# A change to a kernel

A Trainium2 kernel in raw Bass. Each change is traced through the code before it is run; then its result is given, and at the end why.

## The inputs

The reference program's inputs, by name, type and shape:

~~~text
x: float32 [16, 128, 256]
itok_B_0_6: int32 [16]
L0_cond_W: float32 [256, 256]
L0_cond_A: float32 [8, 16, 256]
L0_cond_Bm: float32 [8, 256, 16]
L0_cond_scalings: float32 [8]
L0_ffn_gate_w: float32 [32, 256]
L0_ffn_Wg: float32 [32, 256, 96]
L0_ffn_Wu: float32 [32, 256, 96]
L0_ffn_Wd: float32 [32, 96, 256]
L0_ffn_cWg: float32 [16, 256, 128]
L0_ffn_cWu: float32 [16, 256, 128]
L0_ffn_cWd: float32 [16, 128, 256]
~~~

## The kernel

This version passes the check below. Parts that the changes do not touch are left out, as marked.

~~~python
from contextlib import ExitStack
import concourse.bass as bass
from concourse import mybir
F32 = mybir.dt.float32
F32R = mybir.dt.float32r
F16 = mybir.dt.float16
BF16 = mybir.dt.bfloat16
I32 = mybir.dt.int32
U32 = mybir.dt.uint32
# ... lines 10 to 15 stand in the diff
SMALL_SCALE = 0.05
UNROLL = 4
SIGMOID_FLOOR = -87.4
def moe_kernel(nc, x_blocks, x_rows, adapter_index, cond_w, cond_a, cond_b, scalings, gate,
               large_up, small_up, large_down, small_down, cond_rank, out):
    GROUPS, _, KC, _ = x_blocks.shape
    BLOCKS = GROUPS * UNROLL
    D = KC * P
    TOKENS = BLOCKS * P
    EXPERTS = gate.shape[2]
    CHUNKS = small_down.shape[1]
    INTER = large_down.shape[0]
    CINTER = small_down.shape[0]
    HID = INTER + CINTER
    RANK = cond_rank
    ADAPTERS = P // RANK
    TILES = (TOKENS * TOP_K + EXPERTS * (P - 1)) // P
    ITERS = -(-TILES // UNROLL)
    SPLIT_FIRST = CHUNKS * 5 // 8
    POOL_SPLITS = SPLIT_FIRST - 4
    LAST = TILES - (ITERS - 1) * UNROLL
# ... lines 37 to 51 stand in the diff
        def sem(name):
            return ctx.enter_context(nc.semaphore(name))
        bank = [ctx.enter_context(nc.psum_tensor(f"bank{i}", [P, 512], F32)) for i in range(8)]
# ... lines 55 to 62 stand in the diff
        w_low = sb("w_low", [P, CHUNKS, KC, 2 * CINTER], F32R)
        with ExitStack() as early:
            def sb_early(name, shape, dt=F32):
                return early.enter_context(nc.sbuf_tensor(name, shape, dt))
# ... lines 67 to 78 left out
            index_c = sb_early("index_c", [P, BLOCKS])
            adapter_scale = sb_early("adapter_scale", [P, BLOCKS])
# ... lines 81 to 86 stand in the diff
            wanted = sb_early("wanted", [P, UNROLL, 8])
            chosen = sb_early("chosen", [P, EXPERTS, UNROLL], BF16)
            chosen_sum = sb_early("chosen_sum", [P, EXPERTS, UNROLL], BF16)
            chosen_before = sb_early("chosen_before", [P, GROUPS + 1, EXPERTS], BF16)
            keyed = sb_early("keyed", [P, UNROLL, EXPERTS])
            group_key = sb_early("group_key", [P, UNROLL, EXPERTS])
            top_key = sb_early("top_key", [P, UNROLL, 8])
            key_int = sb_early("key_int", [P, 2, UNROLL, TOP_K], I32)
        with ExitStack() as late:
            def sb_late(name, shape, dt=F32):
# ... lines 97 to 104 stand in the diff
            tile_end = sb_late("tile_end", [P, EXPERTS])
            slot_base = sb_late("slot_base", [P, EXPERTS])
            key = sb_late("key", [P, BLOCKS, EXPERTS])
            key_base = sb_late("key_base", [P, EXPERTS])
            top_slot = sb_late("top_slot", [P, BLOCKS, 8])
            slot_int = sb_late("slot_int", [P, 2, BLOCKS, TOP_K], I32)
# ... lines 111 to 132 stand in the diff
        tile_expert = sb("tile_expert", [P, 1])
# ... lines 134 to 144 stand in the diff
        silu_g = sb("silu_g", [P, 2, HID])
        hidden = sb("hidden", [P, 2, HID])
# ... lines 147 to 149 left out
        small_down_loaded = sem("small_down_loaded")
        small_up_loaded = sem("small_up_loaded")
# ... lines 152 to 158 stand in the diff
        constants_made = sem("constants_made")
        x_loaded = [sem(f"x_loaded{g}") for g in range(GROUPS)]
        xa_ready = sem("xa_ready")
        xa_scaled = sem("xa_scaled")
        hT_ready = sem("hT_ready")
# ... lines 164 to 181 stand in the diff
        counts_ready = sem("counts_ready")
        vec = sem("vec")
        tile_hots = sem("tile_hots")
        hots_used = sem("hots_used")
        table_ready = sem("table_ready")
        tile_expert_ready = sem("tile_expert_ready")
        expert_row_ready = sem("expert_row_ready")
        expert_table_ready = sem("expert_table_ready")
# ... lines 190 to 196 stand in the diff
        silu_ready = sem("silu_ready")
        hidden_ready = sem("hidden_ready")
        hiddenT_ready = sem("hiddenT_ready")
        hiddenT_copied = sem("hiddenT_copied")
# ... lines 201 to 208 stand in the diff
        positions = bank[6][:, 0:EXPERTS * UNROLL].rearrange("p (e u) -> p e u", u=UNROLL)
        def ahead(j, last, before_last):
            left = (LAST if last else UNROLL + LAST if before_last else COLUMNS) - j
            return left > 2
        block = ctx.enter_context(nc.Block())
        @block.sync
        def _(sp):
            def load_x(g):
                sp.dma_start(xT[:, g, :, :], x_blocks[g]).then_inc(x_loaded[g], 16)
            sp.dma_start(w_a[:, :, :], cond_a).then_inc(small_loaded, 16)
            load_x(0)
            sp.dma_start(w_cond[:, :, :], cond_w).then_inc(small_loaded, 16)
            sp.dma_start(index_sb[:, :], adapter_index).then_inc(small_loaded, 16)
            sp.dma_start(scaling_sb[:, :], scalings).then_inc(small_loaded, 16)
            sp.dma_start(w_b[:, :], cond_b).then_inc(small_loaded, 16)
            sp.dma_start(w_gate[:, :, :], gate).then_inc(small_loaded, 16)
# ... lines 225 to 263 stand in the diff
                      allow_small_or_imprecise_dtypes=True).then_inc(iotas_made, 1)
            pool.iota(iota_row[:, :], [[1, P]], base=0, channel_multiplier=0,
                      allow_small_or_imprecise_dtypes=True).then_inc(iotas_made, 1)
            pool.iota(iota_half[:, :], [[1, P]], base=0, channel_multiplier=0,
                      allow_small_or_imprecise_dtypes=True).then_inc(iotas_made, 1)
            pool.iota(token_value[:, :], [[P, BLOCKS]], base=1, channel_multiplier=1,
# ... lines 270 to 277 stand in the diff
            pool.memset(reset_e[:, :, 0:1], 0.0).then_inc(constants_made, 1)
            pool.memset(reset_b[:, :, 1:UNROLL], 1.0).then_inc(constants_made, 1)
            pool.memset(reset_b[:, :, 0:1], 0.0).then_inc(constants_made, 1)
# ... lines 281 to 286 stand in the diff
                for k in range(TOP_K - POOL_HOTS, TOP_K):
                    ins = pool.tensor_scalar(row_hot[:, b, k, :], iota_half[:, :], slot_row[:, b, k:k + 1],
                                             token_value[:, b:b + 1], ALU.is_equal, ALU.mult)
# ... lines 290 to 302 stand in the diff
                    .then_inc(low_by_pool, 1)
# ... lines 304 to 338 stand in the diff
            act.wait_ge(small_up_loaded, 16)
            act.wait_ge(rows_placed, GROUPS)
# ... lines 341 to 384 stand in the diff
            def chain(ins):
                steps[0] += 1
                ins.then_inc(vec, 1)
                dve.wait_ge(vec, steps[0])
            dve.wait_ge(iotas_made, 6)
# ... lines 390 to 403 left out
            def scale_xa(g):
                dve.wait_ge(xa_ready, g + 1)
                dve.tensor_tensor(xa[:, :, :], bank[0][:, :].rearrange("p (u t) -> p u t", u=UNROLL),
# ... lines 407 to 416 stand in the diff
                    ins.then_inc(route_step, 1)
# ... lines 418 to 423 stand in the diff
                dve.sem_inc(vector_turns, 1)
                for j in range(UNROLL):
                    last = dve.max(top8[:, j, :], score[:, j, 0:EXPERTS])
                link(last)
                link(dve.tensor_copy(wanted[:, :, 0:TOP_K], top8[:, :, 0:TOP_K]))
                dve.sem_inc(vector_turns, 1)
# ... lines 430 to 437 stand in the diff
                                            flat(chosen[:, :, :]), 0.0, ALU.mult, ALU.add))
                dve.tensor_tensor(chosen_before[:, bass.ds(g + 1, 1), :].rearrange("p o e -> p (o e)"),
# ... lines 440 to 445 stand in the diff
                    done[0] += 1
                    ins.then_inc(place_step, 1)
                    dve.wait_ge(place_step, g * PLACE_STEPS + done[0])
                blocks = bass.ds(g * UNROLL, UNROLL)
                dve.wait_ge(positions_ready, g + 1)
# ... lines 451 to 457 stand in the diff
                dve.tensor_copy(key[:, blocks, :], group_key[:, :, :])
                link(last)
                link(dve.tensor_copy(key_int[:, 0, :, :], top_key[:, :, 0:TOP_K]))
                link(dve.tensor_scalar(key_int[:, 1, :, :], key_int[:, 0, :, :], P - 1, None, ALU.bitwise_and))
                dve.tensor_copy(slot_row[:, blocks, :], key_int[:, 1, :, :]).then_inc(rows_placed, 1)
                assert done[0] == PLACE_STEPS
                dve.wait_ge(rows_placed, g + 1)
                for j in range(UNROLL):
                    b = bass.ds(g * UNROLL + j, 1)
                    for k in range(TOP_K - POOL_HOTS):
                        ins = dve.tensor_scalar(row_hot[:, b, k, :].rearrange("p o t -> p (o t)"), iota_half[:, :],
                                                slot_row[:, b, k:k + 1].rearrange("p o k -> p (o k)"),
# ... lines 470 to 481 stand in the diff
            chain(dve.tensor_scalar(tiles_int[:, 1, :], tiles_int[:, 0, :], 7, None, ALU.arith_shift_right))
            chain(dve.tensor_copy(expert_tiles[:, :], tiles_int[:, 1, :]))
# ... lines 484 to 496 left out
            def make_tile_hots(r, first=False):
                for s in range(RING):
# ... lines 499 to 501 left out
                    dve.tensor_tensor(tile_hot[:, s, :, :],
                                      iota_half[:, 0:COLUMNS].unsqueeze(1).broadcast_to([P, TOP_K, COLUMNS]),
                                      slot_tile[:, b, :].rearrange("p o k -> p (o k)").unsqueeze(2)
                                      .broadcast_to([P, TOP_K, COLUMNS]), ALU.is_equal).then_inc(tile_hots, 1)
# ... lines 506 to 508 left out
            chain(dve.tensor_scalar(past[:, :], tile_end[:, :], part_index[:, 0:1], None, ALU.is_le))
# ... lines 510 to 519 stand in the diff
                    .then_inc(low_by_vector, 1)
# ... lines 521 to 523 left out
            row = bank[1][0:1, 0:COLUMNS + UNROLL].rearrange("p (i u) -> p i u", u=UNROLL)
            dve.tensor_copy(expert_table[0:1, :, 0:UNROLL], row[:, 0:ITERS, :])
# ... lines 526 to 542 stand in the diff
            for c in range(SPLIT_FIRST, CHUNKS):
                make_low(c)
            def split_low(t, j):
                dve.wait_ge(high_made, t + 1)
                dve.tensor_tensor(tileT_low[:, j % 2, :, :], tileT[:, j % 2, :, :],
                                  tileT_high[:, j % 2, :, :].bitcast(F32), ALU.subtract).then_inc(low_made, 1)
            def copy_tileT(t, j, first=False):
                dve.wait_ge(tileT_ready, t + 1)
# ... lines 551 to 554 left out
            def multiply(t, j, first=False):
# ... lines 556 to 558 left out
                dve.tensor_tensor(hidden[:, j % 2, :], silu_g[:, j % 2, :], bank[2 + j % 2][:, HID:2 * HID],
                                  ALU.mult).then_inc(hidden_ready, 1)
            def copy_hiddenT(t, j, first=False):
                dve.wait_ge(hiddenT_ready, t + 1)
                if not first:
# ... lines 564 to 570 stand in the diff
                    if ahead(j, last, before_last):
                        copy_tileT(t + 2, j + 2)
# ... lines 573 to 625 stand in the diff
            pe.wait_ge(constants_made, 11)
            def project_a(g):
                for c in range(KC):
                    last = pe.matmul(bank[0][:, :], w_a[:, c, :],
                                     xT[:, bass.ds(g, 1), c, :].rearrange("p o t -> p (o t)"),
                                     start=c == 0, stop=c == KC - 1)
                last.then_inc(xa_ready, 1)
            def dense(g):
                if g:
                    pe.wait_ge(hT_copied, KC * g)
# ... lines 636 to 640 left out
            def project_b(g):
                pe.wait_ge(xa_scaled, g + 1)
                for o in range(KC):
                    pe.matmul(bank[1 + o][:, :], w_b[:, o * P:(o + 1) * P],
                              xa[:, :, :].rearrange("p u t -> p (u t)"), start=False, stop=True)\
                        .then_inc(hT_ready, 1)
            def finish_group(g, first=False):
                pe.wait_ge(hT_copied, KC * (g + 1))
                for j in range(UNROLL):
# ... lines 650 to 653 left out
                    for c in range(KC):
# ... lines 655 to 661 stand in the diff
                last.then_inc(logits_ready, 1)
            def place(g):
                pe.wait_ge(chosen_ready, g + 1)
                if g:
                    pe.wait_ge(positions_read, g)
                pe.matmul(positions, ones[:, :],
                          chosen_before[:, g, :].unsqueeze(2).broadcast_to([P, EXPERTS, UNROLL]),
                          start=True, stop=False)
                pe.matmul(positions, ones[:, :], chosen_sum[:, :, :], start=False, stop=False)
                pe.matmul(positions, not_earlier[:, :], chosen[:, :, :], start=False, stop=True)\
                    .then_inc(positions_ready, 1)
# ... lines 673 to 684 left out
            place(GROUPS - 2)
            finish_group(GROUPS - 1)
# ... lines 687 to 694 stand in the diff
                for s in range(RING):
# ... lines 696 to 712 stand in the diff
                last.then_inc(tileT_ready, 1)
            def load_expert(t):
                _, experts = nc.values_load_multi_w_load_instructions(
                    expert_table[0:1, t // UNROLL, t % UNROLL:t % UNROLL + 1], engines=[PE_ENGINE],
                    min_val=0, max_val=EXPERTS - 1, skip_runtime_bounds_check_because="the table is clamped to it")
                return experts[0], experts[0] // 2
# ... lines 719 to 744 left out
            def down(t, expert):
# ... lines 746 to 748 left out
                if t >= 2:
                    pe.wait_ge(down_copied, t - 1)
# ... lines 751 to 755 left out
            pe.wait_ge(expert_table_ready, 1)
            now, coming = load_expert(0), load_expert(1)
            pe.wait_ge(small_down_scaled, 1)
            pe.wait_ge(weights_loaded, 16 * (BLOCKS + 1))
# ... lines 760 to 763 left out
            pe.wait_ge(low_by_vector, CHUNKS - POOL_SPLITS)
# ... lines 765 to 779 left out
def layout(x, itok, W, A, Bm, scalings, gate_w, Wg, Wu, Wd, cWg, cWu, cWd):
    import numpy as np
    blocks, rows, d = x.shape
    kc = d // P
    experts, rank = A.shape[0], A.shape[1]
    def split_rows(w):
        return w.reshape(kc, P, w.shape[-1]).transpose(1, 0, 2)
    def up(g, u):
        w = np.concatenate([g, u], axis=2)
# ... lines 789 to 795 stand in the diff
        "cond_b": Bm.transpose(0, 2, 1).reshape(experts * rank, d),
        "scalings": np.repeat(scalings, rank)[:, None],
# ... lines 798 to 819 left out
~~~

## The check

Each version is built for the chip and then run in the instruction-level simulator with its race detector on. The run must end, and the outputs must be finite and agree with the reference within bounds. A version can fail by a data race, a semaphore race, a deadlock, NaN or inf, wrong values, a read of memory that it has not written, or a refusal by the build. The simulator fills memory that was never written with NaN and refuses most reads of bytes that still belong to an earlier tile. The race detector takes semaphore waits and drains, with what follows from them, as order. Queue order serves between TensorE's matmuls and transposes, except in the row-tile case below; on another engine it does not order a compute instruction's write after an earlier compute instruction's read, whatever the distance. It also counts as data races, when nothing orders them, two engines on one PSUM bank and 32-partition quadrant, reads included; two matmuls from different row tiles of one tiling mode into one bank and quadrant; and two Pool instructions in which different Q7 cores both read or both write the same 16 partitions, the cores being counted from each operand's start partition. A wait on an engine's compute instruction covers its earlier compute instructions. Most reads of SBUF or PSUM bytes last written under another tensor's name are refused, padding included.

## Change 1, to the kernel above

~~~diff
--- before.py
+++ after.py
@@ -10,6 +10,7 @@
 ALU = mybir.AluOpType
 ACT = mybir.ActivationFunctionType
 PE_ENGINE = mybir.EngineType.PE
+ACT_ENGINE = mybir.EngineType.Activation
 AX_X = mybir.AxisListType.X
 P = 128
 TOP_K = 4
@@ -37,15 +38,19 @@
     COLUMNS = ITERS * UNROLL
     POOL_HOTS = 3
     RING = 4
+    ROW = D + EXPERTS
+    H_RING, H_AHEAD = 2 * UNROLL, UNROLL + 1
+    SUMS = 2
+    PIECES = 4
     KEY_STEP = 2 * TOKENS
     FILLER, TAKEN = -1.0, -2.0
     BLOCK_EXPERTS, BLOCK_CHUNKS = EXPERTS // BLOCKS, CHUNKS // BLOCKS
-    ROUTE_STEPS = 7
+    ROUTE_STEPS = 8
+    WEIGH_STEPS = 3
     PLACE_STEPS = 5
     assert KEY_STEP * (EXPERTS + 1) < 1 << 24 and EXPERTS == 2 * CHUNKS and COLUMNS <= P - UNROLL and CINTER == P
-    h_dram = nc.dram_tensor("h_rows", [TOKENS, D], F32).ap()
-    SPARE = 2 * UNROLL
-    y_dram = nc.dram_tensor("y_rows", [TOP_K * TOKENS + SPARE * P, D], F32).ap()
+    h_dram = nc.dram_tensor("h_rows", [TOKENS, ROW], F32).ap()
+    sum_dram = [nc.dram_tensor(f"sum{i}", [TOKENS + P, D], F32).ap() for i in range(SUMS)]
     with ExitStack() as ctx:
         def sb(name, shape, dt=F32):
             return ctx.enter_context(nc.sbuf_tensor(name, shape, dt))
@@ -55,8 +60,7 @@
         w_large_up = sb("w_large_up", [P, EXPERTS, KC, 2 * INTER])
         w_large_down = sb("w_large_down", [INTER, EXPERTS, D])
         w_small_down = sb("w_small_down", [P, CHUNKS, D])
-        BACK = CHUNKS * KC * 2 * CINTER // (TOP_K * D)
-        with nc.sbuf_tensor("y_back", [P, BACK, TOP_K, D], F32) as y_back:
+        with nc.sbuf_tensor("sum_back1", [P, BLOCKS * D], F32) as sum_back1:
             pass
         with nc.sbuf_tensor("w_small_up", [P, CHUNKS, KC, 2 * CINTER], F32) as w_small_up:
             pass
@@ -81,6 +85,11 @@
             xa = sb_early("xa", [P, UNROLL, P])
             hT = sb_early("hT", [P, KC, UNROLL, P])
             exp_neg = sb_early("exp_neg", [P, UNROLL, EXPERTS])
+            shifted = sb_early("shifted", [P, UNROLL, EXPERTS])
+            probs = sb_early("probs", [P, UNROLL, EXPERTS])
+            picked = sb_early("picked", [P, UNROLL, EXPERTS])
+            sums = sb_early("sums", [P, 3, UNROLL])
+            chosen_rows = sb_early("chosen_rows", [P, UNROLL, EXPERTS])
             score = sb_early("score", [P, UNROLL, EXPERTS + 8 - TOP_K])
             marked = sb_early("marked", [P, UNROLL, EXPERTS + 8 - TOP_K])
             top8 = sb_early("top8", [P, UNROLL, 8])
@@ -97,8 +106,9 @@
                 return late.enter_context(nc.sbuf_tensor(name, shape, dt))
             sb_late("place_of_early", [P, SPLIT_FIRST, KC, 2 * CINTER])
             iota_half = sb_late("iota_half", [P, P], F16)
-            empty_value = sb_late("empty_value", [P, COLUMNS])
-            zeros = sb_late("zeros", [P, TOP_K * COLUMNS], F16)
+            empty_value = sb_late("empty_value", [P, 1])
+            zeros = sb_late("zeros", [P, P], F16)
+            zero_rows = sb_late("zero_rows", [P, D])
             expert_key = sb_late("expert_key", [P, EXPERTS])
             tiles_int = sb_late("tiles_int", [P, 2, EXPERTS], I32)
             expert_tiles = sb_late("expert_tiles", [P, EXPERTS])
@@ -111,22 +121,14 @@
             tile_hot = sb_late("tile_hot", [P, RING, TOP_K, COLUMNS], F16)
             past = sb_late("past", [P, EXPERTS])
             empty = sb_late("empty", [P, COLUMNS])
-            ranked = sb_late("ranked", [P, TOP_K, COLUMNS])
             target = sb_late("target", [P, COLUMNS])
         w_high = sb("w_high", [P, CHUNKS, KC, 2 * CINTER], F32R)
         with nc.sbuf_tensor("xT", [P, GROUPS, KC, UNROLL * P], F32) as xT:
             pass
-        with nc.sbuf_tensor("rank", [P, BLOCKS, EXPERTS], F32) as rank,\
-                nc.sbuf_tensor("picked", [P, BLOCKS, EXPERTS], F32) as picked:
-            pass
-        x_sb = sb("x_sb", [P, BLOCKS, D])
+        sum_back0 = sb("sum_back0", [P, BLOCKS * D])
         part_index = sb("part_index", [P, 1])
         identity = sb("identity", [P, P])
         reset_e = sb("reset_e", [P, UNROLL, EXPERTS])
-        chosen_rows = sb("chosen_rows", [P, BLOCKS, EXPERTS])
-        probs = sb("probs", [P, BLOCKS, EXPERTS])
-        sums = sb("sums", [P, 5, BLOCKS])
-        route_weight = sb("route_weight", [P, TOP_K, BLOCKS])
         slot_row = sb("slot_row", [P, BLOCKS, TOP_K])
         slot_tile = sb("slot_tile", [P, BLOCKS, TOP_K], F16)
         token_value = sb("token_value", [P, BLOCKS])
@@ -134,11 +136,12 @@
         expert_table = sb("expert_table", [1, ITERS, 2 * UNROLL], I32)
         scatter_table = sb("scatter_table", [P, COLUMNS], I32)
         gather_table = sb("gather_table", [P, COLUMNS], I32)
-        h_sb = sb("h_sb", [P, UNROLL, D])
-        y_sb = h_sb
+        with nc.sbuf_tensor("h_sb", [P, H_RING, ROW], F32) as h_sb:
+            pass
+        h_tile = sb("h_tile", [P, H_RING, ROW])
         with nc.sbuf_tensor("row_hot", [P, BLOCKS, TOP_K, P], F16) as row_hot:
             pass
-        h_tile = sb("h_tile", [P, UNROLL, D])
+        y_sb = sb("y_sb", [P, UNROLL, D])
         tileT = sb("tileT", [P, 2, KC, P])
         tileT_high = sb("tileT_high", [P, 2, KC, P], F32R)
         tileT_low = sb("tileT_low", [P, 2, KC, P], F32R)
@@ -152,7 +155,9 @@
         w_high_made = sem("w_high_made")
         low_by_pool = sem("low_by_pool")
         low_by_vector = sem("low_by_vector")
-        weighed = sem("weighed")
+        zero_rows_made = sem("zero_rows_made")
+        sums_cleared = sem("sums_cleared")
+        pieces_loaded = [sem(f"pieces_loaded{n}") for n in range(PIECES)]
         high_made = sem("high_made")
         low_made = sem("low_made")
         iotas_made = sem("iotas_made")
@@ -164,18 +169,20 @@
         hT_copied = sem("hT_copied")
         rows_ready = sem("rows_ready")
         rows_copied = sem("rows_copied")
+        weights_put = sem("weights_put")
         h_stored = [sem(f"h_stored{j}") for j in range(UNROLL)]
         logits_ready = sem("logits_ready")
         route_step = sem("route_step")
         clamped_ready = sem("clamped_ready")
-        logits_copied = sem("logits_copied")
         shifted_ready = sem("shifted_ready")
         exp_ready = sem("exp_ready")
         probs_ready = sem("probs_ready")
+        probs_read = sem("probs_read")
         chosen_ready = sem("chosen_ready")
         positions_ready = sem("positions_ready")
         positions_read = sem("positions_read")
         place_step = sem("place_step")
+        weigh_step = sem("weigh_step")
         rows_placed = sem("rows_placed")
         pool_row_hots = sem("pool_row_hots")
         vector_row_hots = sem("vector_row_hots")
@@ -190,7 +197,7 @@
         tables_written = sem("tables_written")
         small_down_scaled = sem("small_down_scaled")
         vector_turns = sem("vector_turns")
-        gathered = [sem(f"gathered{j}") for j in range(UNROLL)]
+        gathered = [sem(f"gathered{j}") for j in range(H_RING)]
         tileT_ready = sem("tileT_ready")
         tileT_copied = sem("tileT_copied")
         up_ready = sem("up_ready")
@@ -201,8 +208,6 @@
         down_ready = sem("down_ready")
         down_copied = sem("down_copied")
         scattered = [sem(f"scattered{j}") for j in range(UNROLL)]
-        x_rows_loaded = sem("x_rows_loaded")
-        y_loaded = [sem(f"y_loaded{j}") for j in range(BACK)]
         out_ready = sem("out_ready")
         out_stored = sem("out_stored")
         logits = bank[5][:, 0:UNROLL * EXPERTS].rearrange("p (u e) -> p u e", u=UNROLL)
@@ -225,39 +230,44 @@
             for g in range(1, GROUPS):
                 load_x(g)
             sp.dma_start(w_large_down[:, :, :], large_down).then_inc(weights_loaded, 16)
-            def store_h(b, j):
+            def store_h(g, half, j):
+                b = (g * 2 + half) * UNROLL + j
                 sp.wait_ge(rows_copied, b + 1)
-                sp.dma_start(h_dram[bass.ds(b * P, P), :], h_sb[:, j, :]).then_inc(h_stored[j], 16)
+                sp.wait_ge(weights_put, g * 2 + half + 1)
+                sp.dma_start(h_dram[bass.ds(b * P, P), :], h_sb[:, half * UNROLL + j, :]).then_inc(h_stored[j], 16)
             def load_weights(b):
                 e = bass.ds(b * BLOCK_EXPERTS, BLOCK_EXPERTS)
                 sp.dma_start(w_large_up[:, e], large_up[:, e]).then_inc(weights_loaded, 16)
                 c = bass.ds(b * BLOCK_CHUNKS, BLOCK_CHUNKS)
                 sp.dma_start(w_small_down[:, c], small_down[:, c]).then_inc(small_down_loaded, 16)
-            with sp.Fori(0, GROUPS) as g:
-                for j in range(UNROLL):
-                    b = g * UNROLL + j
-                    load_weights(b)
-                    store_h(b, j)
+            with sp.Fori(0, GROUPS // 2) as g:
+                for half in range(2):
+                    for j in range(UNROLL):
+                        load_weights((g * 2 + half) * UNROLL + j)
+                    for j in range(UNROLL):
+                        store_h(g, half, j)
             sp.dma_start(w_small_up[:, :, :, :], small_up).then_inc(small_up_loaded, 16)
-            sp.wait_ge(weighed, 1)
-            with sp.Fori(0, BLOCKS) as b:
-                sp.wait_ge(tileT_ready, b + 2 * UNROLL)
-                sp.dma_start(x_sb[:, bass.ds(b, 1), :], x_rows[:, bass.ds(b, 1), :]).then_inc(x_rows_loaded, 16)
+            sp.dma_start(sum_dram[0][0:TOKENS, :], x_rows).then_inc(sums_cleared, 16)
+            sp.wait_ge(zero_rows_made, 1)
+            for b in range(BLOCKS):
+                sp.dma_start(sum_dram[1][b * P:(b + 1) * P, :], zero_rows[:, :]).then_inc(sums_cleared, 16)
+            for n in range(SUMS):
+                sp.dma_start(sum_dram[n][TOKENS:, :], zero_rows[:, :]).then_inc(sums_cleared, 16)
             for j in range(UNROLL):
                 sp.wait_ge(scattered[j], 16 * (ITERS if j < LAST else ITERS - 1))
-            y_view = y_dram[0:TOP_K * TOKENS, :].rearrange("(k b p) d -> b p k d", k=TOP_K, p=P)
-            def load_y(b, j):
-                sp.dma_start(y_back[:, j, :, :], y_view[b]).then_inc(y_loaded[j], 16)
-            def store_out(b):
-                sp.wait_ge(out_ready, b + 1)
-                sp.dma_start(out[b], x_sb[:, b, :]).then_inc(out_stored, 16)
-            for j in range(BACK):
-                load_y(j, j)
-            for b in range(BLOCKS):
-                store_out(b)
-                if b + BACK < BLOCKS:
-                    load_y(b + BACK, b % BACK)
-            sp.wait_ge(out_stored, 16 * BLOCKS)
+            RUN = BLOCKS * D // PIECES
+            back = [sum_back0, sum_back1]
+            rows = [s[0:TOKENS, :].rearrange("(p i) d -> p (i d)", p=P) for s in sum_dram]
+            out_rows = out.rearrange("b p d -> (b p d)").rearrange("(p r) -> p r", p=P)
+            for n in range(PIECES):
+                for i in range(SUMS):
+                    sp.dma_start(back[i][:, n * RUN:(n + 1) * RUN], rows[i][:, n * RUN:(n + 1) * RUN])\
+                        .then_inc(pieces_loaded[n], 16)
+            for n in range(PIECES):
+                sp.wait_ge(out_ready, n + 1)
+                sp.dma_start(out_rows[:, n * RUN:(n + 1) * RUN], sum_back0[:, n * RUN:(n + 1) * RUN])\
+                    .then_inc(out_stored, 16)
+            sp.wait_ge(out_stored, 16 * PIECES)
         @block.gpsimd
         def _(pool):
             pool.iota(part_index[:, :], [[1, 1]], base=0, channel_multiplier=1,
@@ -270,8 +280,8 @@
                       allow_small_or_imprecise_dtypes=True).then_inc(iotas_made, 1)
             pool.iota(expert_key[:, :], [[KEY_STEP, EXPERTS]], base=KEY_STEP, channel_multiplier=0,
                       allow_small_or_imprecise_dtypes=True).then_inc(iotas_made, 1)
-            pool.iota(empty_value[:, :], [[0, COLUMNS // SPARE], [P, SPARE]], base=TOP_K * TOKENS + 1,
-                      channel_multiplier=1, allow_small_or_imprecise_dtypes=True).then_inc(iotas_made, 1)
+            pool.iota(empty_value[:, :], [[0, 1]], base=TOKENS + 1, channel_multiplier=1,
+                      allow_small_or_imprecise_dtypes=True).then_inc(iotas_made, 1)
             pool.memset(ones[:, :], 1.0).then_inc(constants_made, 1)
             pool.memset(zeros[:, :], 0.0).then_inc(constants_made, 1)
             pool.memset(reset_e[:, :, 1:EXPERTS], 1.0).then_inc(constants_made, 1)
@@ -281,6 +291,7 @@
             pool.memset(chosen_before[:, 0, :], 0.0).then_inc(constants_made, 1)
             pool.memset(score[:, :, EXPERTS:], FILLER).then_inc(constants_made, 1)
             pool.memset(wanted[:, :, TOP_K:], FILLER).then_inc(constants_made, 1)
+            pool.memset(zero_rows[:, :], 0.0).then_inc(zero_rows_made, 1)
             pool.wait_ge(iotas_made, 6)
             for b in range(BLOCKS):
                 pool.wait_ge(rows_placed, b // UNROLL + 1)
@@ -290,13 +301,13 @@
                 ins.then_inc(pool_row_hots, 1)
             def gather(t):
                 pool.indirect_dma_start(
-                    h_tile[:, t % UNROLL, :], None, h_dram[:, :],
+                    h_tile[:, t % H_RING, :], None, h_dram[:, :],
                     bass.IndirectOffsetOnAxis(gather_table[:, t:t + 1].bitcast(U32), 0))\
-                    .then_inc(gathered[t % UNROLL], 16)
+                    .then_inc(gathered[t % H_RING], 16)
             def scatter(t):
                 pool.indirect_dma_start(
-                    y_dram[:, :], bass.IndirectOffsetOnAxis(scatter_table[:, t:t + 1].bitcast(U32), 0),
-                    y_sb[:, t % UNROLL, :], None).then_inc(scattered[t % UNROLL], 16)
+                    sum_dram[t % SUMS][:, :], bass.IndirectOffsetOnAxis(scatter_table[:, t:t + 1].bitcast(U32), 0),
+                    y_sb[:, t % UNROLL, :], None, compute_op=ALU.add).then_inc(scattered[t % UNROLL], 16)
             for c in range(POOL_SPLITS):
                 pool.wait_ge(w_high_made, c + 1)
                 pool.tensor_tensor(w_low[:, c], w_small_up[:, c], w_high[:, c].bitcast(F32), ALU.subtract)\
@@ -304,35 +315,45 @@
             pool.wait_ge(tables_written, 1)
             for j in range(UNROLL):
                 pool.wait_ge(h_stored[j], 16 * GROUPS)
-            for t in range(UNROLL):
+            for t in range(H_AHEAD):
                 gather(t)
+            pool.wait_ge(sums_cleared, 16 * (BLOCKS + 1 + SUMS))
             for t in range(TILES):
-                if t + UNROLL < TILES:
-                    pool.wait_ge(tileT_ready, t + 1)
-                    gather(t + UNROLL)
+                if t + H_AHEAD < TILES:
+                    n = t + H_AHEAD
+                    if n >= H_RING:
+                        pool.wait_ge(tileT_ready, n - H_RING + 1)
+                        pool.wait_ge(down_copied, n - H_RING + 1)
+                    gather(n)
                 pool.wait_ge(down_copied, t + 1)
+                if t >= SUMS:
+                    pool.wait_ge(scattered[(t - SUMS) % UNROLL], 16 * ((t - SUMS) // UNROLL + 1))
                 scatter(t)
         @block.scalar
         def _(act):
-            def cond_steps(g, first=False):
+            def cond_steps(g, half, first=False):
                 for c in range(KC):
-                    act.wait_ge(hT_ready, g * KC + c + 1)
+                    act.wait_ge(hT_ready, (g * 2 + half) * KC + c + 1)
                     nc.scalar.activation(hT[:, c, :, :], bank[1 + c][:, :].rearrange("p (u t) -> p u t", u=UNROLL),
                                          ACT.Copy).then_inc(hT_copied, 1)
                 for j in range(UNROLL):
-                    act.wait_ge(rows_ready, g * UNROLL + j + 1)
+                    act.wait_ge(rows_ready, (g * 2 + half) * UNROLL + j + 1)
                     if not first:
-                        act.wait_ge(h_stored[j], g * 16)
-                    nc.scalar.activation(h_sb[:, j, :], bank[3 + j % 2][:, 0:D], ACT.Copy)\
+                        act.wait_ge(h_stored[j], (g * 2 + half - 1) * 16)
+                    nc.scalar.activation(h_sb[:, half * UNROLL + j, 0:D], bank[3 + j % 2][:, 0:D], ACT.Copy)\
                         .then_inc(rows_copied, 1)
-                act.wait_ge(clamped_ready, g + 1)
+                act.wait_ge(clamped_ready, g * 2 + half + 1)
                 nc.scalar.activation(exp_neg[:, :, :], exp_neg[:, :, :], ACT.Exp, scale=-1.0)\
                     .then_inc(exp_ready, 1)
-                nc.scalar.activation(probs[:, bass.ds(g * UNROLL, UNROLL), :], logits, ACT.Copy)\
-                    .then_inc(logits_copied, 1)
-            cond_steps(0, first=True)
-            with act.Fori(1, GROUPS) as g:
-                cond_steps(g)
+                act.wait_ge(shifted_ready, g * 2 + half + 1)
+                if not (first and half == 0):
+                    act.wait_ge(probs_read, g * 2 + half)
+                nc.scalar.activation(probs[:, :, :], shifted[:, :, :], ACT.Exp).then_inc(probs_ready, 1)
+            for half in range(2):
+                cond_steps(0, half, first=True)
+            with act.Fori(1, GROUPS // 2) as g:
+                for half in range(2):
+                    cond_steps(g, half)
             act.wait_ge(small_down_loaded, 16 * BLOCKS)
             nc.scalar.activation(w_small_down[:, :, :], w_small_down[:, :, :], ACT.Copy, scale=SMALL_SCALE)\
                 .then_inc(small_down_scaled, 1)
@@ -341,44 +362,43 @@
             act.wait_ge(counts_ready, 1)
             for c in range(SPLIT_FIRST):
                 nc.scalar.activation(w_high[:, c], w_small_up[:, c], ACT.Copy).then_inc(w_high_made, 1)
-            act.wait_ge(shifted_ready, 1)
-            nc.scalar.activation(probs[:, :, :], probs[:, :, :], ACT.Exp).then_inc(probs_ready, 1)
             act.wait_ge(tables_written, 1)
             act.wait_ge(expert_row_ready, 1)
             for c in range(SPLIT_FIRST, CHUNKS):
                 nc.scalar.activation(w_high[:, c], w_small_up[:, c], ACT.Copy).then_inc(w_high_made, 1)
-            def split_high(t, j):
+            def load_expert(t):
+                _, experts = nc.values_load_multi_w_load_instructions(
+                    expert_table[0:1, t // UNROLL, t % UNROLL:t % UNROLL + 1], engines=[ACT_ENGINE],
+                    min_val=0, max_val=EXPERTS - 1, skip_runtime_bounds_check_because="the table is clamped to it")
+                return experts[0]
+            def split_high(t):
                 act.wait_ge(tileT_copied, t + 1)
-                nc.scalar.activation(tileT_high[:, j % 2, :, :], tileT[:, j % 2, :, :], ACT.Copy)\
+                nc.scalar.activation(tileT_high[:, t % 2, :, :], tileT[:, t % 2, :, :], ACT.Copy)\
                     .then_inc(high_made, 1)
-            def silu(t, j, first=False):
+            def silu(t):
                 act.wait_ge(up_ready, t + 1)
-                if not first:
+                if t >= 2:
                     act.wait_ge(hidden_ready, t - 1)
-                nc.scalar.activation(silu_g[:, j % 2, :], bank[2 + j % 2][:, 0:HID], ACT.Silu)\
+                nc.scalar.activation(silu_g[:, t % 2, :], bank[2 + t % 2][:, 0:HID], ACT.Silu)\
                     .then_inc(silu_ready, 1)
-            def copy_y(t, j, i, first=False):
+            def copy_y(t, expert):
                 act.wait_ge(down_ready, t + 1)
-                if not first:
-                    act.wait_ge(scattered[j], 16 * i)
-                nc.scalar.activation(y_sb[:, j, :], bank[6 + j % 2][:, 0:D], ACT.Copy)\
-                    .then_inc(down_copied, 1)
-            def iteration(i, first=False, last=False, before_last=False):
-                for j in range(LAST if last else UNROLL):
-                    t = i * UNROLL + j
-                    if ahead(j, last, before_last):
-                        split_high(t + 2, j + 2)
-                    if not (last and j == LAST - 1):
-                        silu(t + 1, j + 1, first=first and j == 0)
-                    copy_y(t, j, i, first=first)
-            split_high(0, 0)
-            split_high(1, 1)
-            silu(0, 0, first=True)
-            iteration(0, first=True)
-            with act.Fori(1, ITERS - 2) as i:
-                iteration(i)
-            iteration(ITERS - 2, before_last=True)
-            iteration(ITERS - 1, last=True)
+                if t >= UNROLL:
+                    act.wait_ge(scattered[t % UNROLL], 16 * (t // UNROLL))
+                nc.scalar.activation(y_sb[:, t % UNROLL, :], bank[6 + t % 2][:, 0:D], ACT.Copy,
+                                     scale=h_tile[:, t % H_RING, bass.ds(expert + D, 1)]).then_inc(down_copied, 1)
+            act.wait_ge(expert_table_ready, 1)
+            split_high(0)
+            split_high(1)
+            silu(0)
+            for t in range(TILES):
+                expert = load_expert(t)
+                if t + 2 < TILES:
+                    split_high(t + 2)
+                if t + 1 < TILES:
+                    silu(t + 1)
+                act.wait_ge(gathered[t % H_RING], 16 * (t // H_RING + 1))
+                copy_y(t, expert)
         @block.vector
         def _(dve):
             steps = [0]
@@ -407,10 +427,10 @@
                                   adapter_scale[:, bass.ds(g * UNROLL, UNROLL)].unsqueeze(2)
                                   .broadcast_to([P, UNROLL, P]), ALU.mult).then_inc(xa_scaled, 1)
             def over_e(ap):
-                return ap.unsqueeze(2).broadcast_to([P, BLOCKS, EXPERTS])
+                return ap.unsqueeze(2).broadcast_to([P, UNROLL, EXPERTS])
             def flat(ap):
                 return ap.rearrange("p a b -> p (a b)")
-            def route(g):
+            def route(g, first=False):
                 done = [0]
                 def link(ins):
                     done[0] += 1
@@ -418,6 +438,11 @@
                     dve.wait_ge(route_step, g * ROUTE_STEPS + done[0])
                 dve.wait_ge(logits_ready, g + 1)
                 dve.tensor_scalar(exp_neg[:, :, :], logits, SIGMOID_FLOOR, None, ALU.max).then_inc(clamped_ready, 1)
+                link(dve.tensor_reduce(sums[:, 0, :], logits, axis=AX_X, op=ALU.max))
+                if not first:
+                    dve.wait_ge(probs_ready, g)
+                dve.tensor_tensor(shifted[:, :, :], logits, over_e(sums[:, 0, :]), ALU.subtract)\
+                    .then_inc(shifted_ready, 1)
                 dve.wait_ge(exp_ready, g + 1)
                 link(dve.tensor_scalar(exp_neg[:, :, :], exp_neg[:, :, :], 1.0, None, ALU.add))
                 link(dve.reciprocal(score[:, :, 0:EXPERTS], exp_neg[:, :, :]))
@@ -430,8 +455,7 @@
                 for j in range(UNROLL):
                     last = dve.match_replace(marked[:, j, :], wanted[:, j, :], score[:, j, :], TAKEN)
                 link(last)
-                blocks = bass.ds(g * UNROLL, UNROLL)
-                dve.tensor_scalar(chosen_rows[:, blocks, :], marked[:, :, 0:EXPERTS], TAKEN, None, ALU.is_equal)
+                dve.tensor_scalar(chosen_rows[:, :, :], marked[:, :, 0:EXPERTS], TAKEN, None, ALU.is_equal)
                 link(dve.tensor_scalar(chosen[:, :, :].rearrange("p e u -> p u e"), marked[:, :, 0:EXPERTS],
                                        TAKEN, None, ALU.is_equal))
                 link(dve.tensor_tensor_scan(flat(chosen_sum[:, :, :]), flat(reset_b[:, :, :]),
@@ -440,6 +464,23 @@
                                   chosen_before[:, bass.ds(g, 1), :].rearrange("p o e -> p (o e)"),
                                   chosen_sum[:, :, UNROLL - 1], ALU.add).then_inc(chosen_ready, 1)
                 assert done[0] == ROUTE_STEPS
+            def weigh(g, half, first=False):
+                done = [0]
+                def link(ins):
+                    done[0] += 1
+                    ins.then_inc(weigh_step, 1)
+                    dve.wait_ge(weigh_step, g * WEIGH_STEPS + done[0])
+                dve.wait_ge(probs_ready, g + 1)
+                link(dve.tensor_tensor(picked[:, :, :], probs[:, :, :], chosen_rows[:, :, :], ALU.mult))
+                dve.sem_inc(probs_read, 1)
+                link(dve.tensor_reduce(sums[:, 1, :], picked[:, :, :], axis=AX_X, op=ALU.add))
+                link(dve.reciprocal(sums[:, 2, :], sums[:, 1, :]))
+                if not first:
+                    for j in range(UNROLL):
+                        dve.wait_ge(h_stored[j], (g - 1) * 16)
+                dve.tensor_tensor(h_sb[:, half * UNROLL:(half + 1) * UNROLL, D:ROW], picked[:, :, :],
+                                  over_e(sums[:, 2, :]), ALU.mult).then_inc(weights_put, 1)
+                assert done[0] == WEIGH_STEPS
             def place(g):
                 done = [0]
                 def link(ins):
@@ -451,7 +492,7 @@
                 ins = dve.tensor_tensor(keyed[:, :, :], positions.rearrange("p e u -> p u e"),
                                         expert_key[:, :].unsqueeze(1).broadcast_to([P, UNROLL, EXPERTS]), ALU.add)
                 link(ins)
-                link(dve.tensor_tensor(group_key[:, :, :], chosen_rows[:, blocks, :], keyed[:, :, :], ALU.mult))
+                link(dve.tensor_tensor(group_key[:, :, :], chosen_rows[:, :, :], keyed[:, :, :], ALU.mult))
                 dve.sem_inc(positions_read, 1)
                 for j in range(UNROLL):
                     last = dve.max(top_key[:, j, :], group_key[:, j, :])
@@ -470,12 +511,22 @@
                                                 token_value[:, b], ALU.is_equal, ALU.mult)
                     ins.then_inc(vector_row_hots, 1)
             scale_xa(0)
-            with dve.Fori(0, GROUPS - 1) as g:
-                scale_xa(g + 1)
-                route(g)
-                place(g)
-            route(GROUPS - 1)
-            place(GROUPS - 1)
+            scale_xa(1)
+            route(0, first=True)
+            weigh(0, 0, first=True)
+            place(0)
+            scale_xa(2)
+            route(1)
+            weigh(1, 1, first=True)
+            place(1)
+            scale_xa(3)
+            route(2)
+            weigh(2, 0)
+            place(2)
+            route(3)
+            weigh(3, 1)
+            place(3)
+            assert GROUPS == 4
             counts = bank[7][:, 0:EXPERTS]
             dve.wait_ge(counts_ready, 1)
             chain(dve.tensor_scalar(tiles_int[:, 0, :], counts, float(P - 1), None, ALU.add))
@@ -510,10 +561,6 @@
             chain(dve.tensor_reduce(tile_expert[:, :], past[:, :], axis=AX_X, op=ALU.add))
             dve.tensor_scalar(tile_expert[:, :], tile_expert[:, :], float(EXPERTS - 1), None, ALU.min)\
                 .then_inc(tile_expert_ready, 1)
-            dve.wait_ge(logits_copied, GROUPS)
-            chain(dve.tensor_reduce(sums[:, 4, :], probs[:, :, :], axis=AX_X, op=ALU.max))
-            dve.tensor_tensor(probs[:, :, :], probs[:, :, :], over_e(sums[:, 4, :]), ALU.subtract)\
-                .then_inc(shifted_ready, 1)
             def make_low(c):
                 dve.wait_ge(w_high_made, c + 1)
                 dve.tensor_tensor(w_low[:, c], w_small_up[:, c], w_high[:, c].bitcast(F32), ALU.subtract)\
@@ -526,17 +573,9 @@
             dve.tensor_copy(expert_table[0:1, :, UNROLL:UNROLL + 1], row[:, 1:ITERS + 1, 0:1])\
                 .then_inc(expert_table_ready, 1)
             dve.wait_ge(table_ready, 1)
-            tables = bank[0][:, 0:TOP_K * COLUMNS].rearrange("p (k t) -> p k t", k=TOP_K)
-            for k in range(TOP_K):
-                last = dve.tensor_scalar(ranked[:, k, :], tables[:, k, :], 0.0, float(k * TOKENS), ALU.is_gt,
-                                         ALU.mult)
-            chain(last)
-            chain(dve.tensor_tensor(ranked[:, :, :], ranked[:, :, :], tables, ALU.add))
-            chain(dve.tensor_reduce(target[:, :], ranked[:, :, :].rearrange("p k t -> p t k"), axis=AX_X,
-                                    op=ALU.add))
-            chain(dve.scalar_tensor_tensor(empty[:, :], target[:, :], 0.0, empty_value[:, :], ALU.is_equal,
-                                           ALU.mult))
-            chain(dve.scalar_tensor_tensor(target[:, :], target[:, :], -1.0, empty[:, :], ALU.add, ALU.add))
+            table = bank[0][:, 0:COLUMNS]
+            chain(dve.tensor_scalar(empty[:, :], table, 0.0, empty_value[:, 0:1], ALU.is_equal, ALU.mult))
+            chain(dve.scalar_tensor_tensor(target[:, :], table, -1.0, empty[:, :], ALU.add, ALU.add))
             chain(dve.tensor_copy(scatter_table[:, :], target[:, :]))
             dve.tensor_scalar(gather_table[:, :], scatter_table[:, :], TOKENS - 1, None, ALU.bitwise_and)\
                 .then_inc(tables_written, 1)
@@ -564,7 +603,7 @@
                     dve.wait_ge(down_ready, t - 1)
                 dve.tensor_copy(hiddenT[0:INTER, j % 2, 0, :], bank[4 + j % 2][0:INTER, 0:P])
                 dve.tensor_copy(hiddenT[:, j % 2, 1, :], bank[4 + j % 2][:, P:2 * P]).then_inc(hiddenT_copied, 1)
-            def iteration(i, first=False, last=False, before_last=False, beside=None):
+            def iteration(i, first=False, last=False, before_last=False):
                 for j in range(LAST if last else UNROLL):
                     t = i * UNROLL + j
                     copy_hiddenT(t, j, first=first and j < 2)
@@ -573,53 +612,22 @@
                         split_low(t + 2, j + 2)
                     if not (last and j == LAST - 1):
                         multiply(t + 1, j + 1, first=first and j == 0)
-                    if beside:
-                        beside(j)
-            def count_ranks(j):
-                if j < UNROLL - 1:
-                    return
-                for g in range(GROUPS):
-                    blocks = slice(g * UNROLL, (g + 1) * UNROLL)
-                    last = dve.tensor_tensor_scan(flat(rank[:, blocks, :]), flat(reset_e[:, :, :]),
-                                                  flat(chosen_rows[:, blocks, :]), 0.0, ALU.mult, ALU.add)
-                chain(last)
-                chain(dve.tensor_tensor(rank[:, :, :], rank[:, :, :], chosen_rows[:, :, :], ALU.mult))
-            def weigh(k):
-                if k == 0:
-                    dve.wait_ge(probs_ready, 1)
-                    chain(dve.tensor_reduce(sums[:, 0, :], probs[:, :, :], axis=AX_X, op=ALU.add))
-                    chain(dve.reciprocal(sums[:, 1, :], sums[:, 0, :]))
-                chain(dve.scalar_tensor_tensor(picked[:, :, :], rank[:, :, :], float(TOP_K - k), probs[:, :, :],
-                                               ALU.is_equal, ALU.mult))
-                chain(dve.tensor_reduce(route_weight[:, k, :], picked[:, :, :], axis=AX_X, op=ALU.add))
             copy_tileT(0, 0, first=True)
             split_low(0, 0)
             copy_tileT(1, 1, first=True)
             split_low(1, 1)
             multiply(0, 0, first=True)
-            iteration(0, first=True, beside=count_ranks)
-            iteration(1, beside=weigh)
-            over_k = [sums[:, n, :].unsqueeze(1).broadcast_to([P, TOP_K, BLOCKS]) for n in range(4)]
-            chain(dve.tensor_tensor(route_weight[:, :, :], route_weight[:, :, :], over_k[1], ALU.mult))
-            chain(dve.tensor_reduce(sums[:, 2, :], route_weight[:, :, :].rearrange("p k b -> p b k"),
-                                    axis=AX_X, op=ALU.add))
-            chain(dve.reciprocal(sums[:, 3, :], sums[:, 2, :]))
-            dve.tensor_tensor(route_weight[:, :, :], route_weight[:, :, :], over_k[3], ALU.mult).then_inc(weighed, 1)
-            with dve.Fori(2, ITERS - 2) as i:
+            iteration(0, first=True)
+            with dve.Fori(1, ITERS - 2) as i:
                 iteration(i)
             iteration(ITERS - 2, before_last=True)
             iteration(ITERS - 1, last=True)
-            dve.wait_ge(weighed, 1)
-            dve.wait_ge(x_rows_loaded, 16 * BLOCKS)
-            for b in range(BLOCKS):
-                j = b % BACK
-                dve.wait_ge(y_loaded[j], 16 * (b // BACK + 1))
-                for k in range(TOP_K):
-                    ins = dve.scalar_tensor_tensor(x_sb[:, b, :], y_back[:, j, k, :], route_weight[:, k, b:b + 1],
-                                                   x_sb[:, b, :], ALU.mult, ALU.add)
-                    if k < TOP_K - 1:
-                        chain(ins)
-                ins.then_inc(out_ready, 1)
+            RUN = BLOCKS * D // PIECES
+            for n in range(PIECES):
+                dve.wait_ge(pieces_loaded[n], 16 * SUMS)
+                run = slice(n * RUN, (n + 1) * RUN)
+                dve.tensor_tensor(sum_back0[:, run], sum_back0[:, run], sum_back1[:, run], ALU.add)\
+                    .then_inc(out_ready, 1)
         @block.tensor
         def _(pe):
             pe.wait_ge(small_loaded, 16 * 6)
@@ -655,7 +663,7 @@
                         last = pe.transpose(bank[3 + j % 2][:, c * P:(c + 1) * P], hT[:, c, j, :], identity[:, :])
                     last.then_inc(rows_ready, 1)
                     if j == 0 and not first:
-                        pe.wait_ge(logits_copied, g)
+                        pe.wait_ge(shifted_ready, g)
                     for c in range(KC):
                         last = pe.matmul(bank[5][:, j * EXPERTS:(j + 1) * EXPERTS], hT[:, c, j, :],
                                          w_gate[:, c, :], start=c == 0, stop=c == KC - 1)
@@ -687,8 +695,8 @@
             place(GROUPS - 1)
             pe.matmul(bank[7][:, 0:EXPERTS], ones[:, :], chosen_before[:, GROUPS, :], start=True, stop=True)\
                 .then_inc(counts_ready, 1)
-            tables = bank[0][:, 0:TOP_K * COLUMNS]
-            pe.matmul(tables, zeros[:, 0:P], zeros[:, :], start=True, stop=False)
+            table = bank[0][:, 0:COLUMNS]
+            pe.matmul(table, zeros[:, :], zeros[:, 0:COLUMNS], start=True, stop=False)
             with pe.Fori(0, BLOCKS // RING) as r:
                 pe.wait_ge(pool_row_hots, (r + 1) * RING)
                 pe.wait_ge(vector_row_hots, (r + 1) * RING)
@@ -696,17 +704,16 @@
                     b = r * RING + s
                     pe.wait_ge(tile_hots, b + 1)
                     for k in range(TOP_K):
-                        last = pe.matmul(tables[:, k * COLUMNS:(k + 1) * COLUMNS],
-                                         row_hot[:, bass.ds(b, 1), k, :].rearrange("p o t -> p (o t)"),
+                        last = pe.matmul(table, row_hot[:, bass.ds(b, 1), k, :].rearrange("p o t -> p (o t)"),
                                          tile_hot[:, s, k, :], start=False, stop=False)
                     last.then_inc(hots_used, 1)
-            pe.matmul(tables, zeros[:, 0:P], zeros[:, :], start=False, stop=True).then_inc(table_ready, 1)
+            pe.matmul(table, zeros[:, :], zeros[:, 0:COLUMNS], start=False, stop=True).then_inc(table_ready, 1)
             pe.wait_ge(tile_expert_ready, 1)
             pe.matmul(bank[1][0:1, 0:COLUMNS + UNROLL], tile_expert[:, 0:1], identity[:, 0:COLUMNS + UNROLL], start=True, stop=True)\
                 .then_inc(expert_row_ready, 1)
             def transpose_tile(t):
-                j = t % UNROLL
-                pe.wait_ge(gathered[j], (t // UNROLL + 1) * 16)
+                j = t % H_RING
+                pe.wait_ge(gathered[j], (t // H_RING + 1) * 16)
                 for c in range(KC):
                     last = pe.transpose(bank[t % 2][:, c * P:(c + 1) * P], h_tile[:, j, c * P:(c + 1) * P],
                                         identity[:, :])
@@ -789,7 +796,7 @@
         return w.reshape(w.shape[0], kc, P, w.shape[2]).transpose(2, 0, 1, 3)
     arrays = {
         "x_blocks": x.reshape(blocks // UNROLL, UNROLL * rows, kc, P).transpose(0, 3, 2, 1),
-        "x_rows": x.transpose(1, 0, 2),
+        "x_rows": x.reshape(blocks * rows, d),
         "adapter_index": np.broadcast_to(itok[None, :], (P, blocks)),
         "cond_w": split_rows(W.T),
         "cond_a": split_rows(A.reshape(experts * rank, d).T),
~~~

### Trace

1. The hunks in order.
- Constants: `ROW = D + EXPERTS`, `H_RING = 2 * UNROLL`, `SUMS = 2`, `PIECES = 4`. `h_dram` rows widen to ROW. `y_dram` becomes two `sum_dram` tensors.
- SBUF: `sum_back1` takes the place of `y_back`, and `sum_back0` that of `x_sb`. `shifted`, `probs`, `picked`, `sums` and `chosen_rows` become early tensors. `zero_rows` is new in the late area. `h_sb` and `h_tile` share one place with 8 slots. `y_sb` lies over `row_hot`.
- Semaphores: new `zero_rows_made`, `sums_cleared`, `pieces_loaded`, `weights_put`, `probs_read`, `weigh_step`. `gathered` grows to H_RING. `h_stored` stays at UNROLL.
- SP: stores by half; clears of the sums; final loads in pieces.
- Pool: gather ring of 8; scatter with `compute_op=ALU.add`.
- ACT: per-group softmax exponent; `copy_y` scaled by a weight column at `expert + D`.
- DVE: `route`, `weigh` and `place` written out for four groups; simpler table; final addition.
- PE: one table region in bank 0; `logits` guarded by `shifted_ready`; transpose from the ring of 8.
- Layout: `x_rows` is flat.

2. Sizes. `hT` has KC column blocks on banks 1 + c and `rows_ready` uses banks 3 and 4, so KC = 2 and D = 256 fit the code. `assert GROUPS == 4` gives BLOCKS = 16 and TOKENS = 2048. `sum_back0` is 16 * 256 * 4 = 16384 bytes, the same as `xT` (4 * 2 * 512 * 4). The full space total cannot be formed.

3. Routing handshakes. Does the softmax chain deadlock? For group 0, DVE raises `clamped_ready`, reduces the maximum, and raises `shifted_ready`. ACT does `exp_neg`, then waits `shifted_ready` 1 and writes `probs`. DVE `weigh(0)` waits `probs_ready` 1 and raises `probs_read` after the link on `picked`. For group 1, DVE waits `probs_ready` 1 before `shifted`, and ACT waits `probs_read` 1 before `probs`. Counts agree. ROUTE_STEPS = 8 is the former 7 plus the new maximum link; `weigh` has 3 links. PE overwrites bank 5 after `shifted_ready` g, and DVE raises that after both earlier reads of `logits`, since a wait on an engine's compute instruction covers its earlier compute instructions.

4. `h_sb` slot reuse. Write G = 2g + half. ACT writes slots `half * UNROLL + j` at group G, so slot 0 is written at G = 0 and again at G = 2. The guard is `act.wait_ge(h_stored[j], (g * 2 + half - 1) * 16)`: at G = 2 it asks for 16, at G = 3 for 32. DVE has `dve.wait_ge(h_stored[j], (g - 1) * 16)`, again 16 at group 2. If increments arrived in group order, 16 would mean that group 0's store had finished, which is the needed fact.

5. Can another store supply those 16? Both halves use the one `h_stored[j]`, indexed only by j: `.then_inc(h_stored[j], 16)`.
- G = 0: SP waits `rows_copied` and `weights_put` 1, then issues store 0.
- G = 1: ACT has `first=True`, so no `h_stored` wait; `weigh(1, 1, first=True)` has none either. SP issues store 1 after `weights_put` 2. Nothing between the two waits for store 0 to land.
- G = 2: ACT waits for 16 while store 0 and store 1 may both be in flight on `h_stored[0]`. DVE `weigh(2, 0)` comes after the `weights_put` that releases store 1, so its wait is equally exposed.

6. Does issue from one SP queue order them? The Trainium skill's DMA page says completion is not FIFO per issuing engine: each DMA is counted by engines that finish independently, and two DMAs in flight on one semaphore can fill an intermediate count together. It asks for one semaphore per in-flight slot. Eight increments from each store would meet 16 with store 0 still reading slot 0. The old loop waited `g * 16` before every new copy, so each semaphore had one store in flight. The new ring has two and no additional semaphores. This is a wait that different increments can meet, and it also leaves the slot's overwrite unordered.

7. The `h_sb` to `h_tile` change-over: Pool waits for every `h_stored[j]` at 16 * GROUPS before gathering. That is the full total, so it is unambiguous.

8. `zero_rows` lifetime. It is a late tensor, just past `place_of_early` and two or three small tensors. `w_high` takes the released place, so `w_high[:, SPLIT_FIRST]` covers it (one chunk is 2 * 256 * 4 = 2048 bytes). SP reads `zero_rows` by 18 DMAs. ACT then writes the late chunks after `tables_written` and `expert_row_ready` only. `sums_cleared` is awaited by Pool alone, after `tables_written`. Nothing orders those DMA reads before ACT's write: a second fault, a data race, met later.

9. Scatter. `sum_dram[t % 2]` receives tiles t and t + 2; `scattered[(t - SUMS) % UNROLL]` is awaited first. At t = 2 this is `scattered[0]` at 16, and at t = 6 `scattered[0]` at 32. One expert per tile gives unique tokens, and empty rows go to TOKENS + p, within TOKENS + P. `sums_cleared` at 16 * (BLOCKS + 1 + SUMS) equals its 1 + 16 + 2 DMAs.

10. Gather ring. Gather n waits `tileT_ready` and `down_copied` at n - 7: for n = 8, both at 1. Each `gathered` semaphore has one DMA in flight, because the transpose and ACT copy of the previous tenant are done. ACT's own `gathered` wait covers the weight column it reads.

11. `y_sb` over `row_hot`: ACT writes after `down_ready`, which PE raises after its table matmuls. The final pieces load after all `scattered` totals, and `pieces_loaded[n]` is awaited at its full 32.

12. Weighing. Two faults stand: the ambiguous wait on `h_stored[j]` at group 2, and the unordered overwrite of `zero_rows` by `w_high`. The first is met in routing, before any late `w_high` chunk is written. Were the detector to credit same-queue DMA order, the second would remain as a data race. The forecast is a semaphore race on `h_stored`.

Verdict before the run: it fails with a semaphore race (chance of passing: 4 in 100).

### Result

The version failed with a semaphore race.

~~~text
SemaphoreRace: Activation (I-1417) waits for semaphore $128 h_stored0 >= 16, which can be met by SP (I-152) (incremented it to 16) and also by SP (I-264) (incremented it to 32): on hardware the wait may pass after either.
~~~

## Trying a fix

Step 5 found it: I-1417's wait for 16 on h_stored0 accepts SP's I-152 or I-264, because the two halves share `h_stored[j]`; each slot needs its own count. Step 8's `zero_rows` race is mended too: ACT must await the clears before late `w_high`.

~~~diff
--- before.py
+++ after.py
@@ -171,5 +171,5 @@
         rows_copied = sem("rows_copied")
         weights_put = sem("weights_put")
-        h_stored = [sem(f"h_stored{j}") for j in range(UNROLL)]
+        h_stored = [sem(f"h_stored{j}") for j in range(H_RING)]
         logits_ready = sem("logits_ready")
         route_step = sem("route_step")
@@ -235,5 +235,6 @@
                 sp.wait_ge(rows_copied, b + 1)
                 sp.wait_ge(weights_put, g * 2 + half + 1)
-                sp.dma_start(h_dram[bass.ds(b * P, P), :], h_sb[:, half * UNROLL + j, :]).then_inc(h_stored[j], 16)
+                sp.dma_start(h_dram[bass.ds(b * P, P), :], h_sb[:, half * UNROLL + j, :])\
+                    .then_inc(h_stored[half * UNROLL + j], 16)
             def load_weights(b):
                 e = bass.ds(b * BLOCK_EXPERTS, BLOCK_EXPERTS)
@@ -314,6 +315,6 @@
                     .then_inc(low_by_pool, 1)
             pool.wait_ge(tables_written, 1)
-            for j in range(UNROLL):
-                pool.wait_ge(h_stored[j], 16 * GROUPS)
+            for j in range(H_RING):
+                pool.wait_ge(h_stored[j], 16 * (GROUPS // 2))
             for t in range(H_AHEAD):
                 gather(t)
@@ -340,5 +341,5 @@
                     act.wait_ge(rows_ready, (g * 2 + half) * UNROLL + j + 1)
                     if not first:
-                        act.wait_ge(h_stored[j], (g * 2 + half - 1) * 16)
+                        act.wait_ge(h_stored[half * UNROLL + j], g * 16)
                     nc.scalar.activation(h_sb[:, half * UNROLL + j, 0:D], bank[3 + j % 2][:, 0:D], ACT.Copy)\
                         .then_inc(rows_copied, 1)
@@ -365,4 +366,5 @@
             act.wait_ge(tables_written, 1)
             act.wait_ge(expert_row_ready, 1)
+            act.wait_ge(sums_cleared, 16 * (BLOCKS + 1 + SUMS))
             for c in range(SPLIT_FIRST, CHUNKS):
                 nc.scalar.activation(w_high[:, c], w_small_up[:, c], ACT.Copy).then_inc(w_high_made, 1)
@@ -478,5 +480,5 @@
                 if not first:
                     for j in range(UNROLL):
-                        dve.wait_ge(h_stored[j], (g - 1) * 16)
+                        dve.wait_ge(h_stored[half * UNROLL + j], g // 2 * 16)
                 dve.tensor_tensor(h_sb[:, half * UNROLL:(half + 1) * UNROLL, D:ROW], picked[:, :, :],
                                   over_e(sums[:, 2, :]), ALU.mult).then_inc(weights_put, 1)
~~~

Each slot's semaphore now has one store in flight: the second follows `rows_copied` and `weights_put`, hence both waits for 16. Pool awaits 32 on all eight. The `sums_cleared` total orders all `zero_rows` reads before late `w_high` and closes no cycle, since the clears need nothing that ACT does afterwards. Four more semaphores must fit. Left-out lines and the accumulating scatters may still hide a fault, but a pass is likelier. Chance of passing: 77 in 100.

The patched version passed the check.

The patch cures the `h_stored` fault, as the run in the simulator bears out; the ACT wait, which no run tested alone, also awaits the `x_rows` copy and so gives up its overlap with late splits. Two claims are too strong. "each slot needs its own count": one semaphore per group, awaited at its total, would do. "ACT must await the clears": placing `zero_rows` outside the `w_high` area would serve too, if there is room for it.

## Why change 1 failed

The message and the Trainium skill's DMA page give the rule: two DMAs in flight on one semaphore can fill an intermediate count between them. The passing kernel had four slots and waited `g * 16` before each copy after the first group's, so one store was in flight per semaphore. The change puts eight slots on the same four semaphores, and no wait keeps group 1's store from being issued while group 0's is in flight.

On hardware the stored rows could be wrong: `h_sb` slot 0 could be overwritten while its first store still reads it.

The trace in hindsight. Steps 5 and 6 decided it.

Step 2 argues from the banks, but banks 1 to 4 only bound KC at 2; D = 256 is given by the shape of `x`, [16, 128, 256]. The 2048-byte chunk in step 8 uses it.

Step 8's second fault stands in the failing version's code: nothing orders the 18 DMA reads of `zero_rows` before ACT's late `w_high` chunks. The first run stopped earlier and did not show it.

To carry over. When a ring of transfers gains slots, check every wait on its completion semaphores: each transfer on that semaphore that the wait does not count must be issued only after the wait, or only after the transfers that it counts have landed. One transfer in flight per semaphore is one way to have this; a wait for the total of all transfers issued on it so far, with later ones issued after the wait, is another.
